# A change to a kernel

A Trainium2 kernel in raw Bass. Each change is traced through the code before it is run; then its result is given, and at the end why.

## The inputs

From the reference program:

~~~python
kernel_name = 'mk_decoder_preln_d1_seqx_r8_7954e2'
~~~

The reference program's inputs, by name, type and shape:

~~~text
x: float32 [32, 64, 128]
ctx_1024: float32 [32, 64, 128]
mask_Bx1xS2_bk0: bool [32, 1, 64]
L0_attn_wq: float32 [8, 128, 64]
L0_attn_wk: float32 [8, 128, 64]
L0_attn_wv: float32 [8, 128, 64]
L0_attn_wo: float32 [8, 64, 128]
L0_attn_w_lr: float32 [128, 2]
L0_attn_w_target: float32 [128, 128]
L0_attn_w_gates: float32 [128, 8]
L0_attn_rms_w: float32 [128]
L0_xattn_W_out: float32 [128, 128]
L0_xattn_scale: float32 []
L0_xattn_log_C: float32 []
L0_ffn_ln_gamma: float32 [128]
L0_ffn_ln_beta: float32 [128]
L0_ffn_router_w: float32 [8, 128]
L0_ffn_gate_up_w: float32 [8, 512, 128]
L0_ffn_down_w: float32 [8, 128, 256]
~~~

## The kernel

This version passes the check below. Parts that the changes do not touch are left out, as marked.

~~~python
from contextlib import ExitStack
import concourse.bass as bass
import numpy as np
from concourse import mybir
ALU = mybir.AluOpType
ACT = mybir.ActivationFunctionType
F32 = mybir.dt.float32
BF16 = mybir.dt.bfloat16
I32 = mybir.dt.int32
U8 = mybir.dt.uint8
AX_X = mybir.AxisListType.X
P = 128
BATCH, S, D = 32, 64, 128
TOK = BATCH * S
NT = TOK // P
H, DH = 8, 64
# ... lines 17 to 22 stand in the diff
ROW = 132
CAP = TOK + P
JOBS = TOPK * TOK // P + E - 1
SPARE = JOBS - TOPK * TOK // P
PARTS = 4
PART = NT // PARTS
SLOTS = E * CAP + SPARE * P
NOWHERE = 1 << 20
LN_EPS = 1e-5
RMS_EPS = float(np.finfo(np.float32).eps)
ROUTER_EPS = 1e-8
CLAMP = 10000.0
# ... lines 35 to 52 stand in the diff
    c[:, C_EDGE:C_EDGE + NT] = np.arange(NT) * P
    c[:, C_TRI:C_TRI + E * E] = np.tril(np.ones((E, E))).ravel()
    c[:, C_HALF:C_SIDE] = -0.5
    c[:, C_SIDE:] = (np.arange(P)[:, None] // S) == np.arange(2)
    b = np.zeros((P, 3 * P + S), np.float32)
    b[:, 0:P] = np.eye(P)
    b[:, P:2 * P] = np.triu(np.ones((P, P)), 1)
    b[:, 2 * P:3 * P] = 1.0
    b[:, 3 * P:] = np.where(np.arange(S) > np.arange(P)[:, None] % S, FAR, 0.0)
    row = np.zeros((P, NT, TOPK), np.int32)
    row[:] = np.arange(P)[:, None, None] + P * np.arange(NT)[:, None] + TOK * np.arange(TOPK)
    tail = np.zeros((P, ROW), np.float32)
    tail[:, 130] = np.full(P, NOWHERE, np.int32).view(np.float32)
    return c, b, row, tail
def decoder_layer(nc, x, ctx, ctxT, mask, wq, wk, wv, wo, small, woutT, guT, downT, consts,
                  bconsts, rows, tail, out):
    slots = nc.dram_tensor("slots", (SLOTS, ROW), F32, kind="Internal").ap()
    results = nc.dram_tensor("results", (TOPK * TOK, D), F32, kind="Internal").ap()
    with ExitStack() as stack:
        def sb(name, shape, dt=F32):
            return stack.enter_context(nc.sbuf_tensor(name, shape, dt))
        def sem(name):
            return stack.enter_context(nc.semaphore(name))
        cst = sb("cst", [P, C_ALL])
# ... lines 77 to 89 left out
        guT_sb = sb("guT_sb", [P, E, 2 * F])
        downT_sb = sb("downT_sb", [P, E, 2, D])
        rows_sb = sb("rows_sb", [P, NT, TOPK], I32)
        tail_sb = sb("tail_sb", [P, ROW])
        mask_sb = sb("mask_sb", [P, NT], U8)
# ... lines 95 to 101 stand in the diff
        ones_b = bcst[:, 2 * P:3 * P]
        causal_b = bcst[:, 3 * P:3 * P + S]
        warm = sb("warm", [P, 512], BF16)
        x_all = sb("x_all", [P, NT, D])
        res_all = sb("res_all", [P, NT, D])
# ... lines 107 to 118 stand in the diff
        kbd = two("kbd", [P, NJ, 2, 2, S])
        v_sb = two("v_sb", [P, 2, NJ, DH])
        egate = two("egate", [P, H])
        rowmax = two("rowmax", [P, H])
        probs = two("probs", [P, H, S])
        den = two("den", [P, H])
        fac = two("fac", [P, H])
        pT_sb = sb("pT_sb", [P, NJ, P])
        oT_sb = sb("oT_sb", [P, NJ, P])
        x1_sb = two("x1_sb", [P, D])
        stat1 = sb("stat1", [P, 6])
        mv1 = two("mv1", [P, 2])
# ... lines 131 to 137 stand in the diff
        rden = sb("rden", [P, HH, 2])
        a_sb = two("a_sb", [P, 2, HH, XD])
        aT_sb = two("aT_sb", [64, 2, 2, S])
        x2_sb = two("x2_sb", [P, D])
        stat2 = sb("stat2", [P, 6])
        mv2 = two("mv2", [P, 2])
        var2 = two("var2", [P, 2])
# ... lines 145 to 151 stand in the diff
        elog = sb("elog", [P, 2, E])
        esum = sb("esum", [P, 2])
# ... lines 154 to 158 left out
        top = sb("top", [P, 2, TOPK])
        largest = sb("largest", [P, TOPK, 2, E])
        first = sb("first", [P, TOPK, 2, E])
        pick = sb("pick", [P, TOPK, 2])
        onehot = sb("onehot", [P, 2, TOPK, E])
        both_b = sb("both_b", [P, 2, E], BF16)
        total_b = sb("total_b", [P, 2, E], BF16)
# ... lines 166 to 172 stand in the diff
        k_ps = bank[1][:, :].rearrange("p (j b k) -> p j b k", j=NJ, b=2)
        v_ps = bank[2][:, :].rearrange("p (b j e) -> p b j e", b=2, j=NJ)
# ... lines 175 to 178 left out
        b5 = bank[5]
        logit_ps = b5[:, 384:384 + E]
        rank_ps = b5[:, 256:256 + 2 * E].rearrange("p (t e) -> p t e", t=2)
        ca_ps = wide[:, 0:HH * 2 * XC].rearrange("p (h b c) -> p h b c", h=HH, b=2)
        l_x0, l_x = sem("l_x0"), sem("l_x")
        warm_ready = sem("warm_ready")
# ... lines 185 to 192 stand in the diff
        a_stat, a_mean, a_var, a_rstd, t_ready = (
            sem("a_stat"), sem("a_mean"), sem("a_var"), sem("a_rstd"), sem("t_ready"))
# ... lines 195 to 202 left out
        p_turned, pT_ready, o_done, oT_ready, wo_done = (
            sem("p_turned"), sem("pT_ready"), sem("o_done"), sem("oT_ready"), sem("wo_done"))
# ... lines 205 to 210 stand in the diff
        ca_done, rden_ready, a_ready, a_turned, aT_ready, x2_done = (
            sem("ca_done"), sem("rden_ready"), sem("a_ready"), sem("a_turned"), sem("aT_ready"),
# ... lines 213 to 219 left out
        picked = [sem(f"picked{n}") for n in range(PICK_STEPS)]
        both_ready, rank_done, place_ready, at_place, slot_sum, slot_ready = (
# ... lines 222 to 228 stand in the diff
            sem("count_done"), sem("table_step"), sem("table_done"), sem("table_ready"))
        tails_done = sem("tails_done")
# ... lines 231 to 239 left out
        g_sb = [sb(f"g_sb{k}", [P, ROW]) for k in range(RING)]
# ... lines 241 to 251 left out
        over = sb("over", [P, E, NT])
# ... lines 253 to 259 left out
        table = sb("table", [1, 2 * P], I32)
        tail_row = sb("tail_row", [1, E], I32)
        y_all = sb("y_all", [P, TOPK, NT, D])
        def after(eng, semaphore, tile):
            if isinstance(tile, int) and tile < 0:
                return
# ... lines 266 to 285 stand in the diff
                r = nc.values_load(
                    tail_row[0:1, e:e + 1], engines=[kind], min_val=0, max_val=SLOTS - P,
                    skip_runtime_bounds_check_because="e * CAP + a count of at most TOK")
                eng.dma_start(slots[bass.ds(r, P), :], tail_sb[:, :]).then_inc(tails_done, 16)
        def load_results(eng, choice):
            for k in range(RING):
                eng.wait_ge(y_out[k], 16 * len(range(k, JOBS, RING)))
            y_v = results.rearrange("(c t p) d -> p c t d", p=P, c=TOPK)
            for n in range(PARTS):
                eng.dma_start(y_all[:, choice, n * PART:(n + 1) * PART, :],
# ... lines 296 to 298 left out
        def _(sp):
            x_v = x.rearrange("(t p) d -> p t d", p=P)
            sp.dma_start(x_all[:, 0:2, :], x_v[:, 0:2, :]).then_inc(l_x0, 16)
            sp.dma_start(small_sb[:, :], small).then_inc(l_small, 16)
# ... lines 303 to 331 stand in the diff
                after(sp, jtanh_ready, j - RING)
                after(sp, g_turned, j - RING)
                settle(sp)
                r = nc.values_load(
                    table[0:1, bass.ds(j, 1)], engines=[mybir.EngineType.SP], min_val=0,
                    max_val=SLOTS - P,
                    skip_runtime_bounds_check_because="a job of an expert starts within its "
                    "region, and of the others there are at most SPARE")
                sp.dma_start(g_sb[k][:, :], slots[bass.ds(r, P), :]).then_inc(l_job[k], 16)
            for j in range(RING):
                load_job(j, j)
            with sp.Fori(1, JOBS // RING) as lot:
# ... lines 344 to 349 left out
            for n in range(PARTS):
                sp.wait_ge(sum_step, 2 * n + 2)
                sp.dma_start(o_v[:, n * PART:(n + 1) * PART, :],
                             res_all[:, n * PART:(n + 1) * PART, :]).then_inc(stored, 16)
            sp.wait_ge(stored, 16 * PARTS)
        @block.tensor
        def _(pe):
            def mm(o, l, r, start=True, stop=True, **kw):
                return pe.matmul(o, lhsT=l, rhs=r, start=start, stop=stop, **kw)
            def turn_t(t, p):
                after(pe, t_ready, t)
                after(pe, egate_ready, t - 1)
                pe.transpose(tr_ps[:, 0:P], t_sb[p], ident).then_inc(t_turned, 1)
# ... lines 363 to 377 left out
            def gates(t, p):
                after(pe, aT_ready, t - 3)
                mm(gate_ps, tT_sb[p], wgate_sb[:, :]).then_inc(gate_done, 1)
# ... lines 381 to 398 left out
            def attend(t, p):
                after(pe, pT_ready, t)
                settle(pe)
                for j in range(NJ):
                    for b in range(2):
                        for r in range(2):
                            rows = slice(r * 64, r * 64 + 64)
                            ins = mm(oT_ps[rows, j, b * S:(b + 1) * S], v_sb[p][rows, b, j, :],
                                     pT_sb[rows, j, b * S:(b + 1) * S])
                ins.then_inc(o_done, 1)
            def project_o(t, p):
                after(pe, oT_ready, t)
                after(pe, shifted, last(t + 1))
                for j in range(NJ):
                    ins = mm(bank[3][:, 0:D], oT_sb[:, j, :], wo_sb[:, j, :],
                             start=(j == 0), stop=(j == NJ - 1))
                ins.then_inc(wo_done, 1)
            def turn_xq(t, p):
# ... lines 417 to 435 stand in the diff
                for h in range(XH):
                    ins = mm(wide[(h % 2) * 64:(h % 2) * 64 + 64,
# ... lines 438 to 440 left out
            def turn_a(t, p):
                after(pe, a_ready, t)
                if isinstance(t, int) and t == 0:
                    after(pe, tT_ready, t + 3)
                after(pe, xnT_ready, t - 1)
                settle(pe)
# ... lines 447 to 469 left out
            def route(t, p):
# ... lines 471 to 473 left out
                mm(logit_ps, xnT_sb[p], routerT_sb[:, :]).then_inc(logit_done, 1)
# ... lines 475 to 486 left out
            free_bank = wide[:, 512:1024]
            pe.wait_ge(warm_ready, 1)
            keep_warm(9, free_bank)
            def step(i, p):
                q = 1 - p
                drain = isinstance(i, int) and NT <= i < NT + 2
                if isinstance(i, int) and i < 0:
                    pe.wait_ge(l_c, 16)
                if isinstance(i, int) and i == 0:
                    keep_warm(8, free_bank)
                    pe.wait_ge(l_qk, 32)
                    pe.wait_ge(l_v, 16)
# ... lines 499 to 505 stand in the diff
                if has(i, 4):
                    route(i - 4, p)
# ... lines 508 to 515 left out
                if drain:
                    keep_warm(4 if i == NT else 7, bank[2][:, :])
# ... lines 518 to 521 left out
                if isinstance(i, int) and 0 <= i < 2:
                    keep_warm(5, free_bank)
                if drain:
                    keep_warm(3 if i == NT else 6, bank[2][:, :])
                if has(i, 2):
# ... lines 527 to 532 stand in the diff
                    project_v(i, p)
                if has(i, -1):
                    turn_t(i + 1, q)
                if drain:
                    keep_warm(3 if i == NT else 9, bank[2][:, :])
# ... lines 538 to 540 left out
                    turn_xn(i - 3, q)
                if has(i, 1):
# ... lines 543 to 549 stand in the diff
            mm(rank_ps[:, 0], ones_b, total_b[:, 1], start=False).then_inc(count_done, 1)
            pe.wait_ge(table_step, TABLE_STEPS)
            for c in range(2):
                ins = mm(bank[3][0:1, c * P:(c + 1) * P], jval[:, c:c + 1], ident)
# ... lines 554 to 556 left out
            pe.wait_ge(l_gu, 16)
            pe.wait_ge(l_down, 16)
            def turn_g(j, k, lot):
                after(pe, gT_ready, j - 1)
                pe.wait_ge(l_job[k], lot * 16 + 16)
                pe.transpose(gT_ps, g_sb[k][:, 0:D], ident).then_inc(g_turned, 1)
            def gate_up(j, k, e):
                if not job(j, -1):
                    after(pe, gT_ready, j)
                mm(gu_ps[k % 3][:, :], gT_sb[k % 3][:, :], at(guT_sb, e)).then_inc(gu_done, 1)
# ... lines 567 to 602 left out
        def _(act):
            for dst, src, done in ((cst, consts, l_c), (wk_sb, wk, l_qk),
                                   (wo_sb, wo, l_out), (woutT_sb, woutT, l_out),
                                   (mask_sb, mask, l_mask), (rows_sb, rows, l_rows)):
                act.dma_start(dst[:], src).then_inc(done, 16)
# ... lines 608 to 656 left out
            def step(i, p):
                q = 1 - p
                if isinstance(i, int) and i < 0:
                    act.wait_ge(l_small, 16)
                if isinstance(i, int) and i == 0:
                    nc.scalar.activation(xscale[:, 1:2], scal[:, 1:2], ACT.Exp).then_inc(xscale_ready, 1)
                    act.wait_ge(kbd_zeroed, 1)
                if has(i, 0):
                    evacuate_q(i, p)
                if has(i, 3):
                    turn_a(i - 3, q)
                if has(i, 0):
                    evacuate_k(i, p)
                if has(i, 4):
                    router_exp(i - 4, p)
                if has(i, 1):
                    turn_p(i - 1)
                if has(i, 0):
                    gates(i, p)
                if isinstance(i, int) and i == 2:
                    act.wait_ge(xscale_ready, 2)
                if has(i, 2):
                    cross_tanh(i - 2, p)
                    cross_exp(i - 2, p)
                if has(i, 0):
                    softmax(i, p)
                if has(i, 1):
                    turn_o(i - 1)
                if has(i, -1):
                    turn_t(i + 1, q)
                if has(i, 0):
# ... lines 688 to 694 stand in the diff
                nc.scalar.activation(jtanh[k][:, :], gu_ps[k][:, 0:F], ACT.Tanh,
# ... lines 696 to 706 left out
            def job_step(i, k, lot):
# ... lines 708 to 716 left out
        def _(dve):
            def aggregate(mv, st, st_ready, mv_ready, t):
# ... lines 719 to 740 stand in the diff
                nc.vector.tensor_copy(kbd[p][0:64, :, :, 0], k_ps[0:64]).then_inc(k0_ready, 1)
# ... lines 742 to 744 left out
            def shift(t, p):
                after(dve, max_ready, t)
                after(dve, p_turned, t - 2)
                nc.vector.tensor_tensor(probs[p], s_ps, rowmax[p].unsqueeze(2).broadcast_to([P, H, S]),
                                        ALU.subtract).then_inc(shifted, 1)
            def sum_probs(t, p):
                after(dve, probs_ready, t)
                nc.vector.tensor_reduce(den[p], probs[p], AX_X, ALU.add).then_inc(den_ready, 1)
            def factor(t, p):
                after(dve, den_ready, t)
                after(dve, egate_ready, t)
                nc.vector.scalar_tensor_tensor(out=den[p], in0=egate[p], scalar=1.0, in1=den[p],
                                               op0=ALU.add, op1=ALU.mult).then_inc(fac_sum, 1)
# ... lines 758 to 760 left out
            def weigh(t, p):
                after(dve, fac_ready, t)
                nc.vector.tensor_tensor(probs[p], probs[p], fac[p].unsqueeze(2).broadcast_to([P, H, S]),
                                        ALU.mult).then_inc(weighed, 1)
            def residual1(t, p):
                after(dve, wo_done, t)
                nc.vector.tensor_tensor(x1_sb[p], bank[3][:, 0:D], at(x_all, t),
                                        ALU.add).then_inc(x1_ready, 1)
            def take_x1_stats(t, p):
                after(dve, x1_ready, t)
                nc.vector.bn_stats(stat1[:, :], x1_sb[p]).then_inc(x1_stat, 1)
            def take_x1_mean(t, p):
                aggregate(mv1[p], stat1[:, :], x1_stat, x1_mean, t)
            def x1_variance(t, p):
                after(dve, x1_mean, t)
                nc.vector.tensor_scalar(var1[p], mv1[p][:, 1:2], LN_EPS, None,
                                        ALU.add).then_inc(x1_var, 1)
            def cross_query(t, p):
                after(dve, x1_rstd, t)
                after(dve, xq_turned, t - 2)
                nc.vector.tensor_scalar(xq_sb[p], x1_sb[p], mv1[p][:, 0:1], rstd1[p][:, 0:1],
                                        ALU.subtract, ALU.mult).then_inc(xq_ready, 1)
            def spread_query(t, p):
# ... lines 784 to 791 stand in the diff
                nc.vector.reciprocal(rden[:, :, :], ca_ps[:, :, :, XD]).then_inc(rden_ready, 1)
            def cross_weigh(t, p):
                after(dve, rden_ready, t)
                after(dve, a_turned, t - 2)
                for b in range(2):
                    ins = nc.vector.tensor_tensor(
                        a_sb[p][:, b], ca_ps[:, :, b, 0:XD],
                        rden[:, :, b:b + 1].broadcast_to([P, HH, XD]), ALU.mult)
                ins.then_inc(a_ready, 1)
            def residual2(t, p):
                after(dve, x2_done, t)
                after(dve, res_ready, t - 2)
                nc.vector.tensor_tensor(x2_sb[p], b5[:, 0:D], x1_sb[p], ALU.add).then_inc(x2_ready, 1)
            def take_x2_stats(t, p):
                after(dve, x2_ready, t)
                nc.vector.bn_stats(stat2[:, :], x2_sb[p]).then_inc(x2_stat, 1)
            def take_x2_mean(t, p):
                aggregate(mv2[p], stat2[:, :], x2_stat, x2_mean, t)
            def x2_variance(t, p):
                after(dve, x2_mean, t)
                nc.vector.tensor_scalar(var2[p][:, 0:1], mv2[p][:, 1:2], LN_EPS, None, ALU.add)
                nc.vector.tensor_scalar(var2[p][:, 1:2], mv2[p][:, 1:2], 1.0 + LN_EPS,
                                        LN_EPS * LN_EPS, ALU.mult, ALU.add).then_inc(x2_var, 1)
            def norm_x(t, p):
# ... lines 816 to 818 left out
                nc.vector.tensor_scalar(xn_sb[p], x2_sb[p], mv2[p][:, 0:1], rstd2[p][:, 1:2],
                                        ALU.subtract, ALU.mult).then_inc(xn_ready, 1)
            def norm_xhat(t, p):
                nc.vector.tensor_scalar(xhat[p], x2_sb[p], mv2[p][:, 0:1], rstd2[p][:, 0:1],
                                        ALU.subtract, ALU.mult).then_inc(xhat_ready, 1)
# ... lines 824 to 832 left out
            def choose(t, n):
# ... lines 834 to 851 left out
                elif n > 0:
# ... lines 853 to 856 left out
                    elif m == 1:
                        ins = nc.vector.tensor_tensor(
                            largest[:, k], pr[:, :, :],
                            top[:, :, k].unsqueeze(2).broadcast_to([P, 2, E]), ALU.is_ge)
                    elif m == 2:
                        ins = nc.vector.tensor_tensor(first[:, k], largest[:, k], rev2, ALU.mult)
                    elif m == 3:
                        ins = nc.vector.tensor_reduce(pick[:, k], first[:, k], AX_X, ALU.max)
                    else:
                        ins = nc.vector.tensor_tensor(
                            onehot[:, :, k], rev2, pick[:, k].unsqueeze(2).broadcast_to([P, 2, E]),
                            ALU.is_equal)
                ins.then_inc(picked[n], 2)
            def chosen(t):
                after(dve, picked[PICK_STEPS - 1], t + 1)
# ... lines 872 to 884 stand in the diff
                    nc.vector.tensor_tensor(
                        place[:, :, :], rank_ps,
                        cst[:, C_BASE:C_BASE + E].unsqueeze(1).broadcast_to([P, 2, E]),
                        ALU.add).then_inc(place_ready, 2)
                    after(dve, both_ready, t + 1)
                    nc.vector.tensor_tensor(total_b[:, :, :], total_b[:, :, :], both_b[:, :, :],
                                            ALU.add).then_inc(total_ready, 2)
                elif n == 1:
                    after(dve, place_ready, t + 1)
                    for k in range(TOPK):
                        ins = nc.vector.tensor_tensor(scratch[:, :, k], onehot[:, :, k],
                                                      place[:, :, :], ALU.mult)
                    ins.then_inc(at_place, 2)
                elif n == 2:
                    after(dve, at_place, t + 1)
                    nc.vector.tensor_reduce(slot_f[:, :, :], scratch[:, :, :, :], AX_X,
# ... lines 901 to 907 stand in the diff
                ins = nc.vector.memset(kbd[p].rearrange("p j b a k -> p (j b a k)"), 0.0)
            ins.then_inc(kbd_zeroed, 1)
            def step(i, p):
                q = 1 - p
                if isinstance(i, int) and i == 0:
# ... lines 913 to 916 left out
                    nc.vector.tensor_scalar(xscale[:, 0:1], scal[:, 0:1], float(1 / np.sqrt(XD)),
                                            None, ALU.mult).then_inc(xscale_ready, 1)
                if isinstance(i, int) and i == 1:
                    dve.wait_ge(l_c, 16)
                    dve.wait_ge(l_mask, 16)
                    nc.vector.tensor_scalar(valid[:, :], mask_sb[:, :], -1.0, 1.0, ALU.mult,
                                            ALU.add).then_inc(valid_ready, 1)
                    dve.wait_ge(valid_ready, 1)
                    nc.vector.tensor_tensor(
                        side_ok[:, :, :], valid[:, :].unsqueeze(2).broadcast_to([P, NT, 2]),
# ... lines 927 to 933 stand in the diff
                    if pair:
                        for n in steps:
                            choose(i - 5, n)
                def to_slots(n):
                    if n == 0:
                        if pair:
                            place_rows(i - 5, n)
                    elif p == 0 and has(i, 5):
# ... lines 942 to 959 stand in the diff
                    max_logit(i - 4, p)
# ... lines 961 to 1010 left out
                if pair:
# ... lines 1012 to 1015 left out
                if has(i, 1):
# ... lines 1017 to 1023 stand in the diff
            def chain(ins):
# ... lines 1025 to 1028 left out
            lane = cst[:, C_LANE:C_LANE + 1]
            chain(nc.vector.tensor_copy(counts[:, :], b5[:, 256:256 + E]))
            nc.vector.tensor_tensor(tail_row[:, :], counts[0:1, :], cst[0:1, C_BASE:C_BASE + E],
                                    ALU.add).then_inc(tail_row_ready, 1)
            chain(nc.vector.tensor_tensor(
                over[:, :, :], counts[:, :].unsqueeze(2).broadcast_to([P, E, NT]),
# ... lines 1035 to 1053 left out
            def gate(j, k):
                after(dve, jtanh_ready, j)
                nc.vector.scalar_tensor_tensor(out=jtanh[k][:, :], in0=jtanh[k][:, :], scalar=1.0,
                                               in1=gu_ps[k][:, 0:F], op0=ALU.add,
                                               op1=ALU.mult).then_inc(gated, 1)
                after(dve, gated, j)
                after(dve, h_turned, j - 3)
                nc.vector.tensor_tensor(hid[k][:, :], jtanh[k][:, :], gu_ps[k][:, F:2 * F],
                                        ALU.mult).then_inc(hid_ready, 1)
# ... lines 1063 to 1065 left out
            def scale(j, k, lot):
                after(dve, y_done, j)
                after(dve, meta_ready, j)
                if not (isinstance(j, int) and j < RING):
                    dve.wait_ge(y_out[k], lot * 16)
                nc.vector.tensor_scalar(y_sb[k][:, :], y_ps[k % 2], meta[k][:, 0:1], None,
                                        ALU.mult).then_inc(y_ready, 1)
            def job_step(i, k, lot):
                if job(i, 0):
                    if not (isinstance(i, int) and i < RING):
                        dve.wait_ge(y_out[k], lot * 16)
                    keep_meta(i, k)
                    gate(i, k % 3)
                if job(i, 2):
                    scale(i - 2, (k - 2) % RING, lot - (1 if k < 2 else 0))
            jobs_loop(dve, job_step)
            for n in range(PARTS):
                dve.wait_ge(l_y[n], 32)
                r = res_all[:, n * PART:(n + 1) * PART, :]
                for c in range(TOPK):
                    if c > 0:
                        dve.wait_ge(sum_step, 2 * n + c)
                    nc.vector.tensor_tensor(r, r, y_all[:, c, n * PART:(n + 1) * PART, :],
                                            ALU.add).then_inc(sum_step, 1)
        @block.gpsimd
# ... lines 1091 to 1140 stand in the diff
                    nc.gpsimd.tensor_tensor(at(res_all, i - 3), x2_sb[q], xhat[q],
# ... lines 1142 to 1161 stand in the diff
                    after(pool, y_ready, i - 2)
                    settle(pool)
                    nc.gpsimd.indirect_dma_start(
                        results, bass.IndirectOffsetOnAxis(meta[kk][:, 1:2].bitcast(I32), 0),
# ... lines 1166 to 1174 stand in the diff
    for i in range(-1, RING):
        step(i, i % RING, i // RING)
    with eng.Fori(1, (JOBS - 1) // RING) as lot:
        for k in range(RING):
            step(lot * RING + k, k, lot)
    for i in range((JOBS - 1) // RING * RING, JOBS + 2):
        step(i, i % RING, i // RING)
def kernel(**inputs):
    import concourse.bacc as bacc
    from concourse.bass_utils import run_bass_kernel_spmd
    a = {k: np.asarray(v) for k, v in inputs.items()}
    c, b, row, tail = constants()
    ctx = a["ctx_1024"].reshape(TOK, D)
# ... lines 1188 to 1219 left out
~~~

## The check

Each version is built for the chip and then run in the instruction-level simulator with its race detector on. The run must end, and the outputs must be finite and agree with the reference within bounds. A version can fail by a data race, a semaphore race, a deadlock, NaN or inf, wrong values, a read of memory that it has not written, or a refusal by the build. The simulator fills memory that was never written with NaN and refuses most reads of bytes that still belong to an earlier tile. The race detector takes semaphore waits and drains, with what follows from them, as order. Queue order serves between TensorE's matmuls and transposes, except in the row-tile case below; on another engine it does not order a compute instruction's write after an earlier compute instruction's read, whatever the distance. It also counts as data races, when nothing orders them, two engines on one PSUM bank and 32-partition quadrant, reads included; two matmuls from different row tiles of one tiling mode into one bank and quadrant; and two Pool instructions in which different Q7 cores both read or both write the same 16 partitions, the cores being counted from each operand's start partition. A wait on an engine's compute instruction covers its earlier compute instructions. Most reads of SBUF or PSUM bytes last written under another tensor's name are refused, padding included.

## Change 1, to the kernel above

~~~diff
--- before.py
+++ after.py
@@ -17,6 +17,7 @@
 NJ = H // 2
 XH, XD = 16, 8
 HH = XH // 2
+HG = 4
 XC = XD + 1
 E, F = 8, 256
 TOPK = 2
@@ -35,18 +36,18 @@
 FAR = -1e30
 C_ID = 0
 C_HEAD = C_ID + P
-C_BASE = C_HEAD + 8
+C_BASE = C_HEAD + HG
 C_REV = C_BASE + E
 C_LANE = C_REV + E
 C_EDGE = C_LANE + 1
 C_TRI = C_EDGE + NT
 C_HALF = C_TRI + E * E
-C_SIDE = C_HALF + 2
+C_SIDE = C_HALF + 8
 C_ALL = C_SIDE + 2
 def constants():
     c = np.zeros((P, C_ALL), np.float32)
     c[:, C_ID:C_ID + P] = np.eye(P)
-    c[:, C_HEAD:C_HEAD + 8] = (np.arange(P)[:, None] % 64 // XD) == np.arange(8)
+    c[:, C_HEAD:C_HEAD + HG] = (np.arange(P)[:, None] % 32 // XD) == np.arange(HG)
     c[:, C_BASE:C_BASE + E] = np.arange(E) * CAP
     c[:, C_REV:C_REV + E] = E - np.arange(E)
     c[:, C_LANE] = np.arange(P)
@@ -95,7 +96,7 @@
         valid = sb("valid", [P, NT])
         side_ok = sb("side_ok", [P, NT, 2])
         ident = cst[:, C_ID:C_ID + P]
-        half = cst[:, C_HALF:C_HALF + 2]
+        half = cst[:, C_HALF:C_SIDE]
         rev = cst[:, C_REV:C_REV + E]
         ident_b = bcst[:, 0:P]
         before_b = bcst[:, P:2 * P]
@@ -107,12 +108,12 @@
         def two(name, shape, dt=F32):
             t = sb(name, [shape[0], 2] + shape[1:], dt)
             return [t[:, 0], t[:, 1]]
-        ctx_sb = two("ctx_sb", [P, D])
-        ctxT_sb = two("ctxT_sb", [P, P])
-        stat = sb("stat", [P, 6])
-        mv_a = two("mv_a", [P, 2])
-        var_a = two("var_a", [P, 1])
-        rstd_a = two("rstd_a", [P, 1])
+        ctx_all = sb("ctx_all", [P, NT, D])
+        ctxT_all = sb("ctxT_all", [P, TOK])
+        stat_a = sb("stat_a", [P, NT, 6])
+        mv_a = sb("mv_a", [P, NT, 2])
+        var_a = sb("var_a", [P, NT])
+        rstd_a = sb("rstd_a", [P, NT])
         t_sb = two("t_sb", [P, D])
         tT_sb = two("tT_sb", [P, P])
         qT_sb = two("qT_sb", [P, NJ, P])
@@ -131,7 +132,7 @@
         var1 = two("var1", [P, 1])
         rstd1 = two("rstd1", [P, 1])
         xq_sb = two("xq_sb", [P, D])
-        qbd = sb("qbd", [P, 8, P])
+        qbd = sb("qbd", [P, HG, P])
         vcb = two("vcb", [P, XH, 2, XC])
         etanh = sb("etanh", [P, XH * S])
         ex_sb = two("ex_sb", [P, XH, S])
@@ -145,7 +146,7 @@
         rstd2 = two("rstd2", [P, 2])
         xn_sb = two("xn_sb", [P, D])
         xhat = two("xhat", [P, D])
-        pay = sb("pay", [P, 2, TOPK, ROW])
+        pay = two("pay", [P, 2, TOPK, ROW])
         xnT_sb = two("xnT_sb", [P, P])
         logit = sb("logit", [P, 2, E])
         nmax = sb("nmax", [P, 2])
@@ -166,7 +167,7 @@
         place = sb("place", [P, 2, E])
         scratch = sb("scratch", [P, 2, TOPK, E])
         slot_f = sb("slot_f", [P, 2, TOPK])
-        slot_i = sb("slot_i", [P, 2 * TOPK], I32)
+        slot_i = two("slot_i", [P, 2 * TOPK], I32)
         bank = [stack.enter_context(nc.psum_tensor(f"bank{n}", [P, 512], F32)) for n in range(6)]
         wide = stack.enter_context(nc.psum_tensor("wide", [P, 1024], F32))
         qk_ps = bank[0][:, :].rearrange("p (j t) -> p j t", j=NJ)
@@ -185,8 +186,7 @@
         l_c, l_b, l_small = sem("l_c"), sem("l_b"), sem("l_small")
         l_qk, l_v, l_mask, l_out = sem("l_qk"), sem("l_v"), sem("l_mask"), sem("l_out")
         l_rows, l_gu, l_down, l_tail = sem("l_rows"), sem("l_gu"), sem("l_down"), sem("l_tail")
-        l_ctx = [sem("l_ctx0"), sem("l_ctx1")]
-        l_ctxT = [sem("l_ctxT0"), sem("l_ctxT1")]
+        l_ctx, l_ctxT = sem("l_ctx"), sem("l_ctxT")
         kbd_zeroed, zeroed, bcst_ready, xscale_ready, valid_ready = (
             sem("kbd_zeroed"), sem("zeroed"), sem("bcst_ready"),
             sem("xscale_ready"), sem("valid_ready"))
@@ -205,6 +205,7 @@
         x1_ready, x1_stat, x1_mean, x1_var, x1_rstd, xq_ready = (
             sem("x1_ready"), sem("x1_stat"), sem("x1_mean"), sem("x1_var"), sem("x1_rstd"),
             sem("xq_ready"))
+        xs_half = sem("xs_half")
         xq_turned, qbd_ready, xs_done, tanh_ready, ex_ready, vcb_ready = (
             sem("xq_turned"), sem("qbd_ready"), sem("xs_done"), sem("tanh_ready"), sem("ex_ready"),
             sem("vcb_ready"))
@@ -222,7 +223,7 @@
             sem("both_ready"), sem("rank_done"), sem("place_ready"), sem("at_place"),
             sem("slot_sum"), sem("slot_ready"))
         pay_ready = sem("pay_ready")
-        scattered = sem("scattered")
+        scattered = [sem("scattered0"), sem("scattered1")]
         total_ready = sem("total_ready")
         tail_row_ready = sem("tail_row_ready")
         count_done, table_step, table_done, table_ready = (
@@ -266,20 +267,15 @@
             eng.wait_ge(semaphore, tile + 1)
         def settle(eng):
             eng.nop(nofuse=True)
-        def tiles_loop(eng, step):
-            for i in range(-1, 5):
-                step(i, i % 2)
-            with eng.Fori(2, NT // 2 - 1) as n:
-                step(n * 2 + 1, 1)
-                step(n * 2 + 2, 0)
-            for i in range(NT - 1, NT + 4):
+        def tile_steps(step):
+            for i in range(-1, NT + 4):
                 step(i, i % 2)
         def has(i, lag):
-            return not isinstance(i, int) or 0 <= i - lag < NT
+            return 0 <= i - lag < NT
         def at(t3, i):
             return t3[:, bass.ds(i, 1), :].rearrange("p a b -> p (a b)")
         def last(t):
-            return min(t, NT - 1) if isinstance(t, int) else t
+            return min(t, NT - 1)
         def fill_tails(eng, kind, part):
             eng.wait_ge(tail_row_ready, 1)
             for e in range(part * E // 2, (part + 1) * E // 2):
@@ -303,29 +299,19 @@
             sp.dma_start(wq_sb[:, :], wq).then_inc(l_qk, 16)
             sp.dma_start(wv_sb[:, :], wv).then_inc(l_v, 16)
             sp.dma_start(bcst_f[:, :], bconsts).then_inc(l_b, 16)
-            def load_ctx(t, p):
-                after(sp, vcb_ready, t - 2)
-                settle(sp)
-                sp.dma_start(ctx_sb[p], ctx[bass.ds(t * P, P), :]).then_inc(l_ctx[p], 16)
-                after(sp, xs_done, t - 2)
-                settle(sp)
-                sp.dma_start(ctxT_sb[p], ctxT[:, bass.ds(t * P, P)]).then_inc(l_ctxT[p], 16)
-            load_ctx(0, 0)
             sp.dma_start(x_all[:, 2:NT, :], x_v[:, 2:NT, :]).then_inc(l_x, 16)
-            load_ctx(1, 1)
-            for dst, src, done in ((guT_sb, guT, l_gu), (downT_sb, downT, l_down),
-                                   (tail_sb, tail, l_tail)):
+            sp.dma_start(ctx_all[:, :, :], ctx.rearrange("(t p) d -> p t d", p=P)).then_inc(l_ctx, 16)
+            for dst, src, done in ((ctxT_all, ctxT, l_ctxT), (guT_sb, guT, l_gu),
+                                   (downT_sb, downT, l_down), (tail_sb, tail, l_tail)):
                 sp.dma_start(dst[:], src).then_inc(done, 16)
-            with sp.Fori(1, NT // 2) as n:
-                load_ctx(n * 2, 0)
-                load_ctx(n * 2 + 1, 1)
             sp.wait_ge(l_tail, 16)
             for k in range(SPARE):
                 sp.dma_start(slots[E * CAP + k * P:E * CAP + (k + 1) * P, :],
                              tail_sb[:, :]).then_inc(tails_done, 16)
             fill_tails(sp, mybir.EngineType.SP, 0)
             sp.wait_ge(tails_done, 16 * (SPARE + E))
-            sp.wait_ge(scattered, 16 * TOPK * NT)
+            for k in range(2):
+                sp.wait_ge(scattered[k], 16 * TOPK * NT // 2)
             sp.wait_ge(table_ready, 1)
             def load_job(j, k):
                 after(sp, meta_ready, j - RING)
@@ -417,19 +403,25 @@
                 after(pe, xq_ready, t)
                 after(pe, logit_ready, t - 2)
                 pe.transpose(b5[:, 0:P], xq_sb[p], ident).then_inc(xq_turned, 1)
+            def head_group(t, g):
+                rows = slice(g * 32, g * 32 + 32)
+                w = HG * S
+                for b in range(2):
+                    keys = slice(t * P + b * S, t * P + (b + 1) * S)
+                    ins = mm(wide[b * S:(b + 1) * S, g * w:(g + 1) * w],
+                             ctxT_all[rows, keys], qbd[rows, :, b * S:(b + 1) * S],
+                             tile_position=(g * 32, b * S))
+                return ins
             def cross_scores(t, p):
                 after(pe, qbd_ready, t)
-                if isinstance(t, int):
-                    pe.wait_ge(l_ctxT[p], 16 * (t // 2) + 16)
-                else:
-                    pe.wait_ge(l_ctxT[p], (t - p) * 8 + 16)
-                settle(pe)
-                for f in range(2):
-                    for b in range(2):
-                        ins = mm(wide[b * S:(b + 1) * S, f * 512:(f + 1) * 512],
-                                 ctxT_sb[p][f * 64:(f + 1) * 64, b * S:(b + 1) * S],
-                                 qbd[f * 64:(f + 1) * 64, :, b * S:(b + 1) * S])
-                ins.then_inc(xs_done, 1)
+                if t == 0:
+                    pe.wait_ge(l_ctxT, 16)
+                head_group(t, 0)
+                head_group(t, 2).then_inc(xs_half, 1)
+            def cross_scores_rest(t, p):
+                after(pe, xs_half, t)
+                head_group(t, 1)
+                head_group(t, 3).then_inc(xs_done, 1)
             def cross_attend(t, p):
                 after(pe, ex_ready, t)
                 after(pe, vcb_ready, t)
@@ -499,7 +491,7 @@
                     pe.wait_ge(l_small, 16)
                     pe.wait_ge(bcst_ready, 1)
                 if isinstance(i, int) and i == 1:
-                    pe.wait_ge(zeroed, 3)
+                    pe.wait_ge(zeroed, 5)
                     pe.wait_ge(l_out, 32)
                 if has(i, 0):
                     project_q(i, p)
@@ -527,6 +519,8 @@
                     cross_scores(i - 2, p)
                 if has(i, 3):
                     cross_project(i - 3, q)
+                if has(i, 2):
+                    cross_scores_rest(i - 2, p)
                 if has(i, 1):
                     attend(i - 1, q)
                 if has(i, 0):
@@ -543,7 +537,7 @@
                     project_o(i - 1, q)
                 if p == 1 and has(i, 4):
                     rank(i - 4)
-            tiles_loop(pe, step)
+            tile_steps(step)
             pe.wait_ge(total_ready, NT)
             pe.wait_ge(place_ready, NT)
             mm(rank_ps[:, 0], ones_b, total_b[:, 0], stop=False)
@@ -688,7 +682,7 @@
                     evacuate_v(i, p)
                 if has(i, 3):
                     turn_xn(i - 3, q)
-            tiles_loop(act, step)
+            tile_steps(step)
             fill_tails(act, mybir.EngineType.Activation, 1)
             def gate(j, k, kk):
                 after(act, gu_done, j)
@@ -719,22 +713,23 @@
                 after(dve, st_ready, t)
                 settle(dve)
                 nc.vector.bn_aggr(mv, st).then_inc(mv_ready, 1)
-            def x_stats(t):
-                if isinstance(t, int) and t == 0:
+            def x_statistics(first, stop):
+                if first == 0:
                     dve.wait_ge(l_x0, 16)
-                if isinstance(t, int) and t == 2:
+                if first == XGROUPS[1][0]:
                     dve.wait_ge(l_x, 16)
-                nc.vector.bn_stats(stat[:, :], at(x_all, t)).then_inc(a_stat, 1)
-            def x_mean(t, p):
-                aggregate(mv_a[p], stat[:, :], a_stat, a_mean, t)
-            def x_var(t, p):
-                after(dve, a_mean, t)
-                nc.vector.tensor_scalar(var_a[p], mv_a[p][:, 1:2], 1.0 + RMS_EPS, RMS_EPS * LN_EPS,
-                                        ALU.mult, ALU.add).then_inc(a_var, 1)
+                for t in range(first, stop):
+                    nc.vector.bn_stats(stat_a[:, t], x_all[:, t]).then_inc(a_stat, 1)
+                for t in range(first, stop):
+                    dve.wait_ge(a_stat, t + 1)
+                    nc.vector.bn_aggr(mv_a[:, t], stat_a[:, t]).then_inc(a_mean, 1)
+                dve.wait_ge(a_mean, stop)
+                nc.vector.tensor_scalar(var_a[:, first:stop], mv_a[:, first:stop, 1], 1.0 + RMS_EPS,
+                                        RMS_EPS * LN_EPS, ALU.mult, ALU.add).then_inc(a_var, 1)
             def normalize(t, p):
-                after(dve, a_rstd, t)
+                dve.wait_ge(a_rstd, group_of(t) + 1)
                 after(dve, t_turned, t - 2)
-                nc.vector.tensor_scalar(t_sb[p], at(x_all, t), mv_a[p][:, 0:1], rstd_a[p][:, 0:1],
+                nc.vector.tensor_scalar(t_sb[p], x_all[:, t], mv_a[:, t, 0:1], rstd_a[:, t:t + 1],
                                         ALU.subtract, ALU.mult).then_inc(t_ready, 1)
             def evacuate(t, p):
                 after(dve, k_done, t)
@@ -784,8 +779,8 @@
                 after(dve, xq_turned, t)
                 after(dve, xs_done, t - 1)
                 nc.vector.tensor_tensor(
-                    qbd[:, :, :], b5[:, 0:P].unsqueeze(1).broadcast_to([P, 8, P]),
-                    cst[:, C_HEAD:C_HEAD + 8].unsqueeze(2).broadcast_to([P, 8, P]),
+                    qbd[:, :, :], b5[:, 0:P].unsqueeze(1).broadcast_to([P, HG, P]),
+                    cst[:, C_HEAD:C_HEAD + HG].unsqueeze(2).broadcast_to([P, HG, P]),
                     ALU.mult).then_inc(qbd_ready, 1)
             def cross_invert(t, p):
                 after(dve, ca_done, t)
@@ -872,13 +867,14 @@
                 nc.vector.tensor_tensor(both_b[:, :, :], onehot[:, :, 0], onehot[:, :, 1],
                                         ALU.add).then_inc(both_ready, 2)
             def row_extras(t):
-                if not (isinstance(t, int) and t < 2):
-                    dve.wait_ge(scattered, t * 32)
-                nc.vector.tensor_scalar(pay[:, :, :, D], top[:, :, :], 0.5, None, ALU.mult)
-                nc.vector.scalar_tensor_tensor(out=pay[:, :, :, D + 1], in0=top[:, :, :],
+                k, lot = t // 2 % 2, t // 4
+                if lot:
+                    dve.wait_ge(scattered[k], 64 * lot)
+                nc.vector.tensor_scalar(pay[k][:, :, :, D], top[:, :, :], 0.5, None, ALU.mult)
+                nc.vector.scalar_tensor_tensor(out=pay[k][:, :, :, D + 1], in0=top[:, :, :],
                                                scalar=0.5, in1=top[:, :, :], op0=ALU.mult,
                                                op1=ALU.mult)
-                nc.vector.tensor_copy(pay[:, :, :, D + 2].bitcast(I32), rows_sb[:, bass.ds(t, 2), :])
+                nc.vector.tensor_copy(pay[k][:, :, :, D + 2].bitcast(I32), rows_sb[:, bass.ds(t, 2), :])
             def place_rows(t, n):
                 if n == 0:
                     after(dve, rank_done, t + 1)
@@ -901,7 +897,8 @@
                                             ALU.add).then_inc(slot_sum, 2)
                 else:
                     after(dve, slot_sum, t + 1)
-                    nc.vector.tensor_copy(slot_i[:, :], slot_f[:, :, :].rearrange("p t k -> p (t k)")
+                    nc.vector.tensor_copy(slot_i[t // 2 % 2][:, :],
+                                          slot_f[:, :, :].rearrange("p t k -> p (t k)")
                                           ).then_inc(slot_ready, 2)
             nc.vector.memset(warm[:, :], 0.0).then_inc(warm_ready, 1)
             for p in range(2):
@@ -927,7 +924,7 @@
                         cst[:, C_SIDE:C_SIDE + 2].unsqueeze(1).broadcast_to([P, NT, 2]),
                         ALU.mult).then_inc(valid_ready, 1)
                 if isinstance(i, int) and i == 3:
-                    dve.wait_ge(zeroed, 3)
+                    dve.wait_ge(zeroed, 5)
                     dve.wait_ge(l_rows, 16)
                 pair = p == 1 and has(i, 4)
                 def route(*steps):
@@ -942,18 +939,16 @@
                         place_rows(i - 6, n)
                 if has(i, 4):
                     clip_logits(i - 4, p)
-                if has(i, -1):
-                    x_stats(i + 1)
+                if i == -1:
+                    x_statistics(*XGROUPS[0])
                 if has(i, 2):
                     cross_query(i - 2, p)
                 to_slots(1)
-                if has(i, -1):
-                    x_mean(i + 1, q)
                 if has(i, 0):
                     evacuate(i, p)
-                if has(i, -1):
-                    x_var(i + 1, q)
                 to_slots(2)
+                if 0 <= i < len(XGROUPS) - 1:
+                    x_statistics(*XGROUPS[i + 1])
                 if has(i, 2):
                     spread_query(i - 2, p)
                 if has(i, 4):
@@ -1017,7 +1012,7 @@
                     take_x1_mean(i - 1, q)
                 if has(i, 1):
                     x1_variance(i - 1, q)
-            tiles_loop(dve, step)
+            tile_steps(step)
             for n in range(1, 4):
                 place_rows(NT - 2, n)
             n = [0]
@@ -1091,50 +1086,48 @@
         def _(pool):
             def power(dst, src, semaphore):
                 nc.gpsimd.tensor_tensor(dst, src, half[:, 0:dst.shape[1]], ALU.pow).then_inc(semaphore, 1)
-            nc.gpsimd.memset(pay[:, :, 0, D:ROW], 0.0).then_inc(zeroed, 1)
-            nc.gpsimd.memset(pay[:, :, 1, D:ROW], 0.0).then_inc(zeroed, 1)
+            for k in range(2):
+                for c in range(TOPK):
+                    nc.gpsimd.memset(pay[k][:, :, c, D:ROW], 0.0).then_inc(zeroed, 1)
             nc.gpsimd.memset(total_b[:, :, :], 0.0).then_inc(zeroed, 1)
             def values(t, p):
-                if isinstance(t, int):
-                    pool.wait_ge(l_ctx[p], 16 * (t // 2) + 16)
-                else:
-                    pool.wait_ge(l_ctx[p], (t - p) * 8 + 16)
+                if t == 0:
+                    pool.wait_ge(l_ctx, 16)
                 after(pool, ca_done, t - 2)
                 ok = at(side_ok, t).unsqueeze(1)
                 nc.gpsimd.tensor_tensor(
                     vcb[p][:, :, :, 0:XD],
-                    ctx_sb[p].rearrange("p (h d) -> p h d", h=XH).unsqueeze(2).broadcast_to([P, XH, 2, XD]),
+                    ctx_all[:, t].rearrange("p (h d) -> p h d", h=XH).unsqueeze(2).broadcast_to([P, XH, 2, XD]),
                     ok.unsqueeze(3).broadcast_to([P, XH, 2, XD]), ALU.mult)
                 ins = nc.gpsimd.tensor_copy(vcb[p][:, :, :, XD], ok.broadcast_to([P, XH, 2]))
                 ins.then_inc(vcb_ready, 1)
-            def scatter(t):
-                after(pool, slot_ready, t)
-                after(pool, pay_ready, t)
-                settle(pool)
-                for n in range(2):
-                    for k in range(TOPK):
-                        c = n * TOPK + k
-                        nc.gpsimd.indirect_dma_start(
-                            slots, bass.IndirectOffsetOnAxis(slot_i[:, c:c + 1], 0),
-                            pay[:, n, k, :], None, bounds_check=SLOTS - 1,
-                            oob_is_err=False).then_inc(scattered, 16)
+            def scatter(pair, *parts):
+                after(pool, slot_ready, 2 * pair + 1)
+                after(pool, pay_ready, 2 * pair + 1)
+                for c in parts:
+                    nc.gpsimd.indirect_dma_start(
+                        slots, bass.IndirectOffsetOnAxis(slot_i[pair % 2][:, c:c + 1], 0),
+                        pay[pair % 2][:, c // TOPK, c % TOPK, :], None, bounds_check=SLOTS - 1,
+                        oob_is_err=False).then_inc(scattered[pair % 2], 16)
             def step(i, p):
                 q = 1 - p
                 if isinstance(i, int) and i < 0:
                     pool.wait_ge(l_c, 16)
                 if isinstance(i, int) and i == 1:
                     pool.wait_ge(valid_ready, 2)
-                if has(i, -1):
+                if -1 <= i < len(XGROUPS) - 1:
+                    first, stop = XGROUPS[i + 1]
                     after(pool, a_var, i + 1)
-                    power(rstd_a[q], var_a[q], a_rstd)
-                late = isinstance(i, int) and i == NT + 2
-                if p == 0 and has(i, 5) and not late:
-                    scatter(i - 5)
+                    power(rstd_a[:, first:stop], var_a[:, first:stop], a_rstd)
+                pair = (i - 5 - p) // 2
+                spread = 0 <= pair and i < NT + 2
+                if spread:
+                    scatter(pair, p * TOPK)
                 if has(i, 3):
                     after(pool, x2_var, i - 3)
                     power(rstd2[q], var2[q], x2_rstd)
-                if late:
-                    scatter(i - 5)
+                if i == NT + 2:
+                    scatter(pair, *range(2 * TOPK))
                 if has(i, 3):
                     after(pool, xhat_ready, i - 3)
                     settle(pool)
@@ -1142,20 +1135,23 @@
                                             ALU.add).then_inc(res_ready, 1)
                 if has(i, 1):
                     values(i - 1, q)
+                if spread:
+                    scatter(pair, p * TOPK + 1)
+                if has(i, 1):
                     after(pool, x1_var, i - 1)
                     power(rstd1[q], var1[q], x1_rstd)
                 if p == 0 and has(i, 3):
                     after(pool, xn_ready, i - 3)
-                    if not (isinstance(i, int) and i - 4 < 2):
-                        pool.wait_ge(scattered, (i - 4) * 32)
-                    settle(pool)
+                    k, lot = (i - 4) // 2 % 2, (i - 4) // 4
+                    if lot:
+                        pool.wait_ge(scattered[k], 64 * lot)
                     for n in range(2):
                         nc.gpsimd.tensor_copy(
-                            pay[:, n, :, 0:D],
+                            pay[k][:, n, :, 0:D],
                             xn_sb[n].unsqueeze(1).broadcast_to([P, TOPK, D])).then_inc(pay_ready, 1)
-                if isinstance(i, int) and i == NT + 3:
-                    scatter(i - 4)
-            tiles_loop(pool, step)
+                if i == NT + 3:
+                    scatter(NT // 2 - 1, *range(2 * TOPK))
+            tile_steps(step)
             def job_step(i, k, lot):
                 if job(i, 2):
                     kk = (k - 2) % RING
@@ -1166,9 +1162,12 @@
                         y_sb[kk][:, :], None, bounds_check=TOPK * TOK - 1,
                         oob_is_err=False).then_inc(y_out[kk], 16)
             jobs_loop(pool, job_step)
+XGROUPS = ((0, 2), (2, 6), (6, 11), (11, NT))
 PICK_STEPS = 15
 TABLE_STEPS = 12
 RING = 6
+def group_of(t):
+    return next(g for g, (first, stop) in enumerate(XGROUPS) if first <= t < stop)
 def job(i, lag):
     return not isinstance(i, int) or 0 <= i - lag < JOBS
 def jobs_loop(eng, step):
~~~

### Trace

Step 1. Hunks in order.
- `HG = 4`; `C_HEAD` shrinks to 4 columns, and `C_HALF` grows to 8.
- The head mask uses `% 32 // XD`; `half` is 8 wide.
- `ctx_all`, `ctxT_all`, `stat_a`, `mv_a`, `var_a`, `rstd_a` become whole-sequence tensors. `qbd` is halved. `pay` and `slot_i` are doubled.
- `l_ctx`, `l_ctxT` become single semaphores; `xs_half` is new; `scattered` becomes a pair.
- `tiles_loop` becomes the unrolled `tile_steps`; `has` and `last` take ints only.
- SP loads both contexts whole and waits on both `scattered` semaphores.
- PE: `head_group`, `cross_scores`, `cross_scores_rest`; the `zeroed` wait becomes 5.
- DVE: grouped `x_statistics`, `normalize`, `spread_query`, `row_extras`, the `slot_i` write, the step order.
- Pool: memsets, `values`, split `scatter`, powers by group, pay copies. `XGROUPS` and `group_of` are at module level.

Step 2. Constants. Partition d holds head d//8. Group g covers partitions 32g..32g+31, and the mask picks j = (d%32)//8, so head = 4g+j. The output columns are `g * w` with w = 256, plus 64j, which is 64·head. The old layout f·512 + 64j, j<8, is the same. `half[:, 0:dst.shape[1]]` is asked for 1, 2, 4 or 5 columns, and 8 exist, filled by `c[:, C_HALF:C_SIDE] = -0.5`. Numerically nothing moves.

Step 3. Space. Contexts go from 2 KiB to 16 KiB, `pay` adds about 2 KiB, and `qbd` gives back 2 KiB. The printed large tensors (guT 16, downT 8, x/res 16, y_all 16, kbd 8, ex 8 KiB, and others) leave a wide margin below about 208 KiB. The full total cannot be formed because several allocations are left out.

Step 4. Do row tiles meet in one bank? `wide` is two banks. Groups 0 and 1 write columns 0..511 (first bank), groups 2 and 3 write 512..1023 (second). `cross_scores` issues g=0 (row tile 0, first bank) and g=2 (row tile 64, second bank). The two b matmuls of one group share a row tile and write partitions 0-63 and 64-127. Group 1 then hits group 0's bank from row tile 32, where queue order does not serve. Between them stands `after(pe, xs_half, t)`, whose increment rides on the last g=2 matmul; a wait on it covers the earlier g=0 ones. Group 3 after group 2 is covered likewise.

Step 5. Across tiles: g=0 of tile t against g=1 of t-1. `spread_query(t)` waits `after(dve, xs_done, t - 1)`, and PE waits `qbd_ready` t. The `xs_done` increment is on group 3, after group 1. That chain also protects the single `qbd`. `keep_warm` on `free_bank` stops after step 1 in the printed calls, and `cross_scores(0)` runs at step 2.

Step 6. Start flags. The Trainium skill's PSUM page states that a first matmul clears written-bits over the bank, not data. Each matmul of a head group is its own start/stop matmul, so group 0's scores survive group 1's clear.

Step 7. Operand legality. K = 32 at start partition 32g and output start 64b agree with `tile_position=(g * 32, b * S)`; the tensor engine page lists 0/32/64/96 as starts and demands that the position match. The operands are `ctxT_all[rows, keys]` [32,64] and `qbd[rows, :, ...]` [32,4,64], giving 256 columns, within one bank. Whether the builder accepts a 32-row by 64-column tile is not stated explicitly; rows and columns are said to compose.

Step 8. Can `cross_scores_rest` behind `cross_project(i-3)` close a cycle? The body of `cross_project` is left out. Its natural input `aT_ready` comes from ACT's `turn_a(i - 3, q)`, which stands before `cross_tanh(i - 2, p)` in ACT's step. No printed line makes it depend on `xs_done(i-2)`.

Step 9. Statistics. DVE runs group 0 at step -1, and groups 1, 2, 3 at steps 0, 1, 2. Each `bn_aggr` of t waits `a_stat` t+1, and `var_a` waits `a_mean` stop: 2, 6, 11, 16. Pool at step i waits `a_var` ≥ i+2, giving 1, 2, 3, 4. `normalize(2)` waits `a_rstd` 2, `normalize(6)` 3, `normalize(11)` 4, all produced by Pool step 2 at the latest. `l_x` is awaited once before tile 2. Pool step 2 waits on DVE step 2; DVE step 2 first needs `x1_rstd` of tile 0 from Pool step 1, which of DVE needs only step 1. No cycle.

Step 10. Context loads. `values(0)` waits `l_ctx` 16, and `cross_scores(0)` waits `l_ctxT` 16. Each semaphore has one DMA and the buffers are never rewritten, so the removed waits `vcb_ready` and `xs_done` in `load_ctx` have nothing left to guard. The removed `settle` lines are nops; `wait_ge` lines remain ahead of the accesses. Their role in fusion is builder behaviour, not shown.

Step 11. Scatter counts. i=6: pair 0, parts 0 and 1. i=7: (7-5-1)//2 = 0, parts 2 and 3. i=5 gives pair -1, none. i=16 and 17: pair 5. i=18: `spread` false, pair (13)//2 = 6, four parts. i=19: pair 7, four parts. Each parity gets 4 pairs × 64 = 256, equal to SP's `16 * TOPK * NT // 2`. The part index matches the old n·TOPK+k.

Step 12. Reuse of `pay[k]`. The Pool copy at i=8 writes pair 2 into `pay[0]`; lot = 4//4 = 1, wait 64, all four DMAs of pair 0 issued at steps 6 and 7. At i=18: pair 7, k=1, lot 3, wait 192 = pairs 1, 3, 5, the last issued at step 17. Before each threshold only those increments can have been issued, since the next scatter of that parity follows the wait, so partial counts of a later DMA cannot fill it.

Step 13. `slot_i[k]` is overwritten by `place_rows(t, 3)`. Is its read by the DMA finished? `row_extras(t)` waits `scattered[k]` 64·lot on DVE. Its call is left out, but the extras come from `top` and `rows_sb` and belong to the choosing phase at step t+5, ahead of the slot write at t+6. After the loop, `place_rows(14, 3)` writes `slot_i[1]`, and pair 7 reads index 1.

Step 14. Does a scatter see complete payload? `pay_ready` ≥ 2·pair+2 counts two copies per pair; `slot_ready` is a DVE increment after `row_extras`. The memsets give 4+1 = 5 increments, and DVE waits `zeroed` 5 at step 3. Columns D..ROW are initialised in both buffers.

Step 15. Weighing. No fault was followed to a failure. The riskiest new access is group 1's matmul into group 0's bank from another row tile, closed by `after(pe, xs_half, t)`. Residual risk is in builder acceptance of the 32×64 tile and in left-out bodies. The forecast is that the version passes.

Verdict before the run: it passes the check (chance of passing: 80 in 100).

### Result

The version failed with a data race.

~~~text
RaceCondition: Single-core race (core 0)
READ(tail_sb) without proper synchronization with prior op WRITE(tail_sb) that updates l_tail to 16, but this READ only waited on l_tail >= 0. Both are SDMA packets (numbered per (queue, engine) ring, over the whole run, in the order their producers registered them): prior is packets on HWDGE queue of SP (qSPDynamicHW) engines 0,1,2,3,4,5,6,7,8,9,10,11,12,13,14,15 (#10 on engine 0); current is packets on HWDGE queue of Activation (qActDynamicHW) engines 0,1,2,3,4,5,6,7,8,9,10,11,12,13,14,15 (#6 on engine 0): different DMA queues, and nothing but a waited semaphore orders packets across queues. [cut]
Prior Instruction I-62 :  SP DMACopy out=[dt.float32@tail_sb_set:[[132, 128], [1, 132]]] in=[dt.float32@in_tail_set:[[132, 128], [1, 132]]] queue=qSPDynamicHW mode=Copy oob_is_err=True cce_op=AluOpType.bypass single_packet=False ant_dge_precooked=True  update:S[l_tail]+=16
Current Instruction I-3198 : ACT DMACopy out=[dt.float32@slots_set:R[Activation_tmp_3196][[132, 128], [1, 132]], R64[Activation_bcreg1_lo:Activation_bcreg1_hi]] in=[dt.float32@tail_sb_set:[[132, 128], [1, 132]], R64[Activation_bcreg1_lo:Activation_bcreg1_hi]] queue=qActDynamicHW mode=Copy oob_is_err=True cce_op=AluOpType.bypass single_packet=False ant_dge_precooked=True  update:S[tails_done]+=16
~~~

## Trying a fix

The message says that an ACT DMA reads `tail_sb` while having waited only on `l_tail >= 0`. The prior write is SP's load, which raises `l_tail` to 16; the two are on different queues. SP executes `sp.wait_ge(l_tail, 16)` before its own tail copies, but `fill_tails` waits only for `tail_row_ready`, and ACT has no printed wait for the load. Before the change, `load_ctx` issued later context DMAs behind the tail load on SP's queue. Pool and PE waited on their increments, which the Trainium skill's DMA page places after earlier writes of the same engine; that likely ordered ACT indirectly. The change moves both context loads ahead of `tail_sb` and removes the Fori loads. A wait on ACT orders its copies; in the shared helper it would also repeat SP's. PE already waits `l_gu` and `l_down`.

~~~diff
--- before.py
+++ after.py
@@ -684,4 +684,5 @@
                     turn_xn(i - 3, q)
             tile_steps(step)
+            act.wait_ge(l_tail, 16)
             fill_tails(act, mybir.EngineType.Activation, 1)
             def gate(j, k, kk):
~~~

The wait stands before every ACT copy out of `tail_sb`, and the full 16 means the single load has landed. That load waits for no compute engine, and `l_tail` receives no other increment, so neither a cycle nor a counting race is added. No buffer or matmul changes. The remaining risk is a second order that the old context loads carried for a left-out reader, or a fault in the job phase that this race hid. Chance of passing: 88 in 100.

The patched version passed the check.

The run confirms that ordering ACT behind the tail load removes the race and that no further fault shows in this check; the patched version was not run on a chip. It cures the fault with one wait, adds no repeated wait on SP, and keeps the whole change. The account of the indirect order before the change rests partly on left-out lines and was not tested by a run.

## Why change 1 failed

The deciding rule, from the Trainium skill's DMA page, is that only a full completion semaphore orders DMAs on different queues. Before the change, completion of the later context loads likely carried the tail load's landing through the routing results to DVE's counts, and so to ACT. A chip has the same gap: late tail data would put stale bytes in `slots`. The long layer phase makes that improbable, but nothing excludes it.

The trace in hindsight. Step 10 stopped short. Its sentence "the removed waits `vcb_ready` and `xs_done` in `load_ctx` have nothing left to guard" is true of those waits, which protected the reused buffers. The step did not ask what completion of the removed DMAs proved about earlier loads on the SP queue. It treated each load as mattering only to readers of its own buffer.

No step visited `fill_tails`, although its wait and the ACT call are printed. Listing the consumers of `l_tail`, then asking which load issued after the tail ACT could still depend on, would have given the race before the run.

Step 15's forecast of a pass was wrong. Its residual risks named the 32×64 tile and the left-out bodies, while the fault lay in a printed read. The patched version keeps that tile and passes.

To carry over. When a change removes or moves DMAs on a queue, list the loads that were issued before them, and check that every engine reading those buffers still stands, directly or through another engine, behind a wait that covers each load: its own semaphore or a later full completion on the same rings.
